# Attention and FFN phases joined into one Block: FFN start overlapped with the attention epilogue, with PSUM, semaphores and SBUF shared between the two

A Trainium2 kernel in raw Bass, reviewed for correctness before it was run.

## The reference

~~~python
import numpy as np
import jax
import jax.numpy as jnp
def _softmax(x, axis=-1):
    return jax.nn.softmax(x, axis=axis)
def _gelu(x):
    return jax.nn.gelu(x, approximate=True)
def _silu(x):
    return jax.nn.silu(x)
def _sigmoid(x):
    return jax.nn.sigmoid(x)
def _layernorm(x, axis=-1, eps=1e-05):
    m = jnp.mean(x, axis=axis, keepdims=True)
    v = jnp.var(x, axis=axis, keepdims=True)
    return (x - m) / jnp.sqrt(v + eps)
def _scatter_add(tgt, idx, src, axis=0):
    return tgt.at[idx].add(src)
def _segment_sum(src, seg, n):
    return jax.ops.segment_sum(src, seg, n)
kernel_name = 'mk_recurrent_d1_jaxref_r8_622ddb'
def setup_inputs(seed: int=0):
    np.random.seed(seed)
    _w = jnp.asarray
    def _L0_attn_setup():
        import jax, jax.numpy as jnp
        import numpy as np
        import math
        B, S, DM = (1, 256, 512)
        H, HKV, HD = (32, 8, 128)
        EPS = 1e-06
        NEG_INF = -1e+30
        def _alibi_slopes(n_heads: int) -> np.ndarray:
            start = 2 ** (-2 ** (-(math.log2(n_heads) - 3)))
            return np.array([start * start ** i for i in range(n_heads)], dtype=np.float32)
        def _rmsnorm(t, w):
            tf = t.astype(jnp.float32)
            inv = jax.lax.rsqrt(jnp.mean(tf * tf, axis=-1, keepdims=True) + EPS)
            return (tf * inv * w).astype(t.dtype)
        key = jax.random.key(seed)
        ks = jax.random.split(key, 5)
        std = 0.02
        return {'x': jax.random.normal(ks[0], (B, S, DM), dtype=jnp.float32), 'Wq': jax.random.normal(ks[1], (H * HD, DM), dtype=jnp.float32) * std, 'Wk': jax.random.normal(ks[2], (HKV * HD, DM), dtype=jnp.float32) * std, 'Wv': jax.random.normal(ks[3], (HKV * HD, DM), dtype=jnp.float32) * std, 'Wo': jax.random.normal(ks[4], (H * HD, DM), dtype=jnp.float32).T * (std / math.sqrt(2 * 32)), 'q_norm_w': jnp.ones((HD,), dtype=jnp.float32), 'k_norm_w': jnp.ones((HD,), dtype=jnp.float32)}
    _L0_attn_in = _L0_attn_setup()
    def _L0_ffn_setup():
        import jax, jax.numpy as jnp
        import numpy as np
        GROUP_SIZE = 128
        def dequantize(imatrix, scales, zeros, group_size, out_dtype):
            rs = jnp.repeat(scales, group_size, axis=0)
            rz = jnp.repeat(zeros, group_size, axis=0)
            return ((imatrix.astype(rs.dtype) - rz.astype(rs.dtype)) * rs).astype(out_dtype)
        key = jax.random.key(seed)
        ks = jax.random.split(key, 10)
        H, I, G = (512, 1792, GROUP_SIZE)
        B, S = (4, 256)
        x = jax.random.normal(ks[0], (B, S, H), dtype=jnp.float32)
        gate_w = jax.random.randint(ks[1], (H, I), 0, 16, dtype=jnp.int32)
        gate_z = jax.random.randint(ks[2], (H // G, I), 0, 16, dtype=jnp.int32)
        gate_s = jax.random.uniform(ks[3], (H // G, I), dtype=jnp.float32) * 0.01
        up_w = jax.random.randint(ks[4], (H, I), 0, 16, dtype=jnp.int32)
        up_z = jax.random.randint(ks[5], (H // G, I), 0, 16, dtype=jnp.int32)
        up_s = jax.random.uniform(ks[6], (H // G, I), dtype=jnp.float32) * 0.01
        down_w = jax.random.randint(ks[7], (I, H), 0, 16, dtype=jnp.int32)
        down_z = jax.random.randint(ks[8], (I // G, H), 0, 16, dtype=jnp.int32)
        down_s = jax.random.uniform(ks[9], (I // G, H), dtype=jnp.float32) * 0.01
        return {'x': x, 'gate_w': gate_w, 'gate_z': gate_z, 'gate_s': gate_s, 'up_w': up_w, 'up_z': up_z, 'up_s': up_s, 'down_w': down_w, 'down_z': down_z, 'down_s': down_s}
    _L0_ffn_in = _L0_ffn_setup()
    _d = {'L0_attn_x': _L0_attn_in['x'], 'L0_attn_Wq': _L0_attn_in['Wq'], 'L0_attn_Wk': _L0_attn_in['Wk'], 'L0_attn_Wv': _L0_attn_in['Wv'], 'L0_attn_Wo': _L0_attn_in['Wo'], 'L0_attn_q_norm_w': _L0_attn_in['q_norm_w'], 'L0_attn_k_norm_w': _L0_attn_in['k_norm_w'], 'L0_ffn_gate_w': _L0_ffn_in['gate_w'], 'L0_ffn_gate_z': _L0_ffn_in['gate_z'], 'L0_ffn_gate_s': _L0_ffn_in['gate_s'], 'L0_ffn_up_w': _L0_ffn_in['up_w'], 'L0_ffn_up_z': _L0_ffn_in['up_z'], 'L0_ffn_up_s': _L0_ffn_in['up_s'], 'L0_ffn_down_w': _L0_ffn_in['down_w'], 'L0_ffn_down_z': _L0_ffn_in['down_z'], 'L0_ffn_down_s': _L0_ffn_in['down_s']}
    _x0 = _d['L0_attn_x']
    _d['L0_attn_x'] = jax.random.normal(jax.random.fold_in(jax.random.key(seed), 1), (1, 1024, 512), dtype=_x0.dtype)
    del _x0
    return _d
def reference(L0_attn_x, L0_attn_Wq, L0_attn_Wk, L0_attn_Wv, L0_attn_Wo, L0_attn_q_norm_w, L0_attn_k_norm_w, L0_ffn_gate_w, L0_ffn_gate_z, L0_ffn_gate_s, L0_ffn_up_w, L0_ffn_up_z, L0_ffn_up_s, L0_ffn_down_w, L0_ffn_down_z, L0_ffn_down_s):
    def _L0_attn_ref(x, Wq, Wk, Wv, Wo, q_norm_w, k_norm_w):
        import jax, jax.numpy as jnp
        import numpy as np
        import math
        B, S, DM = (1, 256, 512)
        H, HKV, HD = (32, 8, 128)
        EPS = 1e-06
        NEG_INF = -1e+30
        def _alibi_slopes(n_heads: int) -> np.ndarray:
            start = 2 ** (-2 ** (-(math.log2(n_heads) - 3)))
            return np.array([start * start ** i for i in range(n_heads)], dtype=np.float32)
        def _rmsnorm(t, w):
            tf = t.astype(jnp.float32)
            inv = jax.lax.rsqrt(jnp.mean(tf * tf, axis=-1, keepdims=True) + EPS)
            return (tf * inv * w).astype(t.dtype)
        b, s, _ = x.shape
        G = H // HKV
        q = (x @ Wq.T).reshape(b, s, H, HD).transpose(0, 2, 1, 3)
        k = (x @ Wk.T).reshape(b, s, HKV, HD).transpose(0, 2, 1, 3)
        v = (x @ Wv.T).reshape(b, s, HKV, HD).transpose(0, 2, 1, 3)
        q = _rmsnorm(q, q_norm_w)
        k = _rmsnorm(k, k_norm_w)
        qg = q.reshape(b, HKV, G, s, HD)
        scores = jnp.einsum('bkgqd,bksd->bkgqs', qg, k) / math.sqrt(HD)
        slopes = jnp.asarray(_alibi_slopes(H)).reshape(HKV, G)
        pos = jnp.arange(s, dtype=jnp.float32)
        rel = pos[None, :] - pos[:, None]
        bias = jnp.where(rel > 0, NEG_INF, slopes[:, :, None, None] * rel)
        attn = jax.nn.softmax(scores + bias[None], axis=-1)
        out = jnp.einsum('bkgqs,bksd->bkgqd', attn, v)
        out = out.reshape(b, H, s, HD).transpose(0, 2, 1, 3).reshape(b, s, H * HD)
        return out @ Wo.T
    def _L0_ffn_ref(x, gate_w, gate_z, gate_s, up_w, up_z, up_s, down_w, down_z, down_s):
        import jax, jax.numpy as jnp
        import numpy as np
        GROUP_SIZE = 128
        def dequantize(imatrix, scales, zeros, group_size, out_dtype):
            rs = jnp.repeat(scales, group_size, axis=0)
            rz = jnp.repeat(zeros, group_size, axis=0)
            return ((imatrix.astype(rs.dtype) - rz.astype(rs.dtype)) * rs).astype(out_dtype)
        dt = x.dtype
        gate_proj = dequantize(gate_w, gate_s, gate_z, GROUP_SIZE, dt)
        up_proj = dequantize(up_w, up_s, up_z, GROUP_SIZE, dt)
        down_proj = dequantize(down_w, down_s, down_z, GROUP_SIZE, dt)
        gate = jax.nn.silu(jnp.dot(x, gate_proj))
        up = jnp.dot(x, up_proj)
        return jnp.dot(gate * up, down_proj)
    x = L0_attn_x
    xn = _layernorm(x, axis=-1)
    s = _L0_attn_ref(xn, L0_attn_Wq, L0_attn_Wk, L0_attn_Wv, L0_attn_Wo, L0_attn_q_norm_w, L0_attn_k_norm_w)
    g = _silu(_L0_ffn_ref(xn, L0_ffn_gate_w, L0_ffn_gate_z, L0_ffn_gate_s, L0_ffn_up_w, L0_ffn_up_z, L0_ffn_up_s, L0_ffn_down_w, L0_ffn_down_z, L0_ffn_down_s))
    x = x + s * g
    return x
_drawn_inputs = setup_inputs
def setup_inputs(seed=0):
    import zlib
    import numpy as np
    out = dict(_drawn_inputs(seed))
    spreads = {'L0_attn_q_norm_w': (1.0, 0.6), 'L0_attn_k_norm_w': (1.0, 0.6)}
    factors = {'L0_attn_Wq': 8.0,
     'L0_attn_Wk': 8.0,
     'L0_attn_Wv': 5.924,
     'L0_attn_Wo': 5.873,
     'L0_ffn_gate_s': 8.0,
     'L0_ffn_up_s': 8.0,
     'L0_ffn_down_s': 8.0}
    for name, (base, spread) in spreads.items():
        noise = np.random.default_rng([zlib.crc32(name.encode()), seed]).standard_normal(out[name].shape)
        drawn = base * np.exp(spread * noise) if base else spread * noise
        out[name] = jnp.asarray(drawn.astype(out[name].dtype))
    for name, factor in factors.items():
        out[name] = (out[name] * factor).astype(out[name].dtype)
    return out
~~~

## The kernel before

This version passed the check below.

Parts that the change does not touch are left out, as marked.

~~~python
from contextlib import ExitStack
import numpy as np
import concourse.bass as bass
from concourse import mybir
F32 = mybir.dt.float32
F32R = mybir.dt.float32r
I32 = mybir.dt.int32
ALU = mybir.AluOpType
ACT = mybir.ActivationFunctionType
P = 128
TOK, DM = 1024, 512
HEADS, GROUPS, HD = 32, 8, 128
PER = HEADS // GROUPS
HID = 1792
QT = TOK // P
KT = DM // P
IT = HID // P
CH = 512
NC = TOK // CH
CT = CH // P
LN_EPS, RMS_EPS = 1e-5, 1e-6
MASKED = -1e30
ROW = 512
TILES = list(range(QT - 1, -1, -1))
BASE = [P if t == 4 else 0 for t in range(QT)]
CUTS = [[(0, 256)], [(0, 256)], [(0, 384)], [(0, 512)], [(0, 384), (384, 256)], [(0, 512), (512, 256)],
        [(0, 512), (512, 384)], [(0, 512), (512, 512)]]
PBUF = [(0, 1024), (1024, 896), (1920, 768), (2688, 640)]
PBUF_COLS = 3328
STEP = 384
DIAG = [2048 + 1664, 2048]
PT_COLS = 2048 + 1664 + 4 * STEP + STEP
# ... lines 33 to 40 left out
LOTS = [(t, n) for t in TILES for n in range(len(parts(t)))]
PARTS = ["ss0"] + LOTS[:LOTS.index((3, 0))] + ["ss1"] + LOTS[LOTS.index((3, 0)):]
LN_PARTS = QT + 1
# ... lines 44 to 53 left out
PRO = ["kv0", "kv1", "kv2", "kv3", "qc1_0"]
FIRST_KV = (["kv0", "kv1"], ["kv2", "kv3"], [], [])
# ... lines 56 to 68 left out
FIRST, STEADY, LAST = group_order(True, False), group_order(False, False), group_order(False, True)
EPI = ["w1", "w3", "v0_0", "w5", "w7", "w0", "w2", "w4", "w6"]
def split_by_act(name):
    return name[0] in "vq"
class Places:
    def __init__(self, kind, g=None):
        self.order = {"pro": PRO, "first": FIRST, "steady": STEADY, "last": LAST, "epi": EPI}[kind]
        hi = lambda names: sum(map(split_by_act, names))
# ... lines 77 to 96 left out
    def bank(self, name):
        return (self.parity + self.order.index(name)) % 2
assert len(STEADY) % 2 == 0
def f(ap):
    return ap.bitcast(F32)
def staging(stage):
    col = lambda n: stage[:, n * CH:(n + 1) * CH]
    loads = {k: (col(n).bitcast(I32), col(n + 1).bitcast(I32), col(n + 2)) for k, n in (("gate", 0), ("up", 3))}
    return loads, {"gate": col(0), "up": col(3)}
def attention(nc, stack, keep, x, wq, wkv, wo, slopes, qkw, mats, down_sc):
    sb = lambda n, shape, dt=F32: stack.enter_context(nc.sbuf_tensor(n, shape, dt))
    sem = lambda n: stack.enter_context(nc.semaphore(n))
    xh, xl, s_acc = keep["xh"], keep["xl"], keep["s"]
    xs = s_acc[:, :].rearrange("p (i n) -> p i n", i=QT)
    sT = s_acc[:, :].rearrange("p (m n) -> p m n", m=KT)
    pt_h, pt_l = sb("pt_h", [P, PT_COLS], F32R), sb("pt_l", [P, PT_COLS], F32R)
    oT_h, oT_l = sb("oT_h", [P, PER, TOK], F32R), sb("oT_l", [P, PER, TOK], F32R)
    kT_h, kT_l = sb("kT_h", [P, TOK], F32R), sb("kT_l", [P, TOK], F32R)
    v_h, v_l = sb("v_h", [P, QT, HD], F32R), sb("v_l", [P, QT, HD], F32R)
    q_h, q_l = sb("q_h", [P, TOK], F32R), sb("q_l", [P, TOK], F32R)
    wq_h, wq_l = sb("wq_h", [P, KT, HD], F32R), sb("wq_l", [P, KT, HD], F32R)
# ... lines 118 to 131 left out
    stats = sb("stats", [P, QT, 6])
    mv = sb("mv", [P, QT, 2])
    var_e = sb("var_e", [P, QT])
    rstd = sb("rstd", [P, QT])
    shift = sb("shift", [P, QT])
    kss, kms, kinv = sb("kss", [P, QT]), sb("kms", [P, QT]), sb("kinv", [P, QT])
    ssum = sb("ssum", [P, QT])
    ms, root, inv, ninv, coef = (sb(n, [P, QT]) for n in ("ms", "root", "inv", "ninv", "coef"))
    low, rsum, rinv = sb("low", [P, QT]), sb("rsum", [P, QT]), sb("rinv", [P, QT])
    S = [stack.enter_context(nc.psum_tensor(f"S{n}", [P, 2 * CH], F32)) for n in range(2)]
    T = [stack.enter_context(nc.psum_tensor(f"T{n}", [P, CH], F32)) for n in range(2)]
    O = [stack.enter_context(nc.psum_tensor(f"O{n}", [P, CH], F32)) for n in range(2)]
    XN_DVE, XN_ACT = (0, 1, 2, 4, 6), (3, 5, 7)
    LN_BANKS = [T[0][:, :], T[1][:, :]] + [S[n // 2][:, n % 2 * CH:(n % 2 + 1) * CH] for n in range(4)]
    x_in = [sem(f"x_in{i}") for i in range(QT)]
    tab_in = sem("tab_in")
    wq_ld, wkv_ld, wo_ld = sem("wq_ld"), sem("wkv_ld"), sem("wo_ld")
    wq_split, wkv_split, wo_split = sem("wq_split"), sem("wkv_split"), sem("wo_split")
    setup, ln_st, ln_mv, ln_var, ln_rstd, ln_shift = (
        sem("setup"), sem("ln_st"), sem("ln_mv"), sem("ln_var"), sem("ln_rstd"), sem("ln_shift"))
    xn_by_dve, xn_by_act = sem("xn_by_dve"), sem("xn_by_act")
    warm, qk_ready = sem("warm"), sem("qk_ready")
    tr_ready, tr_hi, tr_lo = sem("tr_ready"), sem("tr_hi"), sem("tr_lo")
    out_ready, out_hi, out_free = sem("out_ready"), sem("out_hi"), sem("out_free")
    kss_ready, kms_ready, kinv_ready, kn_ready, v_ready = (
        sem("kss_ready"), sem("kms_ready"), sem("kinv_ready"), sem("kn_ready"), sem("v_ready"))
    kt_ready, kt_hi, kt_lo = sem("kt_ready"), sem("kt_hi"), sem("kt_lo")
    ms_ready = sem("ms_ready")
    root_ready, coef_ready = sem("root_ready"), sem("coef_ready")
    bias_ready, scores_ready, logits_ready = sem("bias_ready"), sem("scores_ready"), sem("logits_ready")
    exps_ready, rinv_ready, probs_ready = sem("exps_ready"), sem("rinv_ready"), sem("probs_ready")
    wq_hi, wkv_hi, wo_hi, v_hi_done = sem("wq_hi"), sem("wkv_hi"), sem("wo_hi"), sem("v_hi_done")
    SETUP = 6
# ... lines 165 to 169 left out
        a, w = PBUF[idx % 4]
        return pb[:, a:a + (t + 1) * P]
    def pt_lot(pt, t, n):
        k0, m = parts(t)[n]
        c, ql = t // CT, t % CT
        if k0 == 0 and c == 1:
            return pt[:, 0:4 * CH].rearrange("p (k w) -> p k w", w=CH)[:, :, ql * P:(ql + 1) * P]
        a = DIAG[c] + ql * P
        return pt[:, a:a + m * STEP].rearrange("p (k w) -> p k w", w=STEP)[:, :, 0:P]
    block = stack.enter_context(nc.Block())
    @block.sync
    def _(sp):
        for i in range(QT):
            if i == 4:
                sp.dma_start(wkv_in[:, :, :], wkv[0]).then_inc(wkv_ld, 16)
            sp.dma_start(xs[:, i, :], x[i]).then_inc(x_in[i], 16)
        sp.dma_start(wq_in[:, :, :], wq[0]).then_inc(wq_ld, 16)
        sp.dma_start(sl[:, :], slopes).then_inc(tab_in, 16)
        sp.dma_start(qk_w[:, :], qkw).then_inc(tab_in, 16)
        sp.dma_start(wo_in[:, :], wo[0]).then_inc(wo_ld, 16)
        sp.dma_start(keep["dsc"][:, :, :], down_sc).then_inc(keep["dsc_in"], 16)
        def group(g, last=False):
            for j in range(PER):
# ... lines 193 to 197 left out
                if j == 0 and not last:
                    sp.wait_ge(wkv_split, g + 2)
                    sp.dma_start(wkv_in[:, :, :], wkv[g + 1]).then_inc(wkv_ld, 16)
                if not (last and j == PER - 1):
                    sp.wait_ge(wq_split, h + 1)
                    sp.dma_start(wq_in[:, :, :], wq[h + 1]).then_inc(wq_ld, 16)
                    sp.wait_ge(wo_split, h + 1)
                    sp.dma_start(wo_in[:, :], wo[h + 1]).then_inc(wo_ld, 16)
        def ffn_load(i):
            for k, (w_i, z_i, s_i) in ffn_in.items():
                w, z, s = (m[i] for m in mats[k])
                sp.dma_start(w_i, w).then_inc(ffn_ld[k], 16)
                sp.dma_start(z_i, z.to_broadcast([P, CH])).then_inc(ffn_ld[k], 16)
                sp.dma_start(s_i, s.to_broadcast([P, CH])).then_inc(ffn_ld[k], 16)
        group(0)
        for g in range(1, GROUPS - 1):
            group(g)
        group(GROUPS - 1, last=True)
        for k in ffn_in:
            sp.wait_ge(ffn_ready[k], 1)
        ffn_load(1)
    @block.gpsimd
    def _(pool):
        g_ = nc.gpsimd
        g_.memset(cst[:, 0:1], -0.5).then_inc(setup, 1)
# ... lines 223 to 225 left out
        g_.iota(rel[:, :], pattern=[[1, TOK]], base=-(TOK - P), channel_multiplier=-1,
                allow_small_or_imprecise_dtypes=True).then_inc(setup, 1)
        pool.wait_ge(setup, 5)
        g_.affine_select(out=ident[:, :], in_=ident[:, :], compare_op=ALU.not_equal, fill=1.0, base=0,
                         pattern=[[-1, P]], channel_multiplier=1).then_inc(setup, 1)
        g_.affine_select(out=rel[:, :], in_=rel[:, :], compare_op=ALU.is_ge, fill=MASKED, base=TOK - P,
                         pattern=[[-1, TOK]], channel_multiplier=1).then_inc(setup, 1)
        for c in range(NC):
            a, _, _ = pt_range(c, CT * c + 3)
            for pt in (pt_h, pt_l):
                g_.memset(f(pt[:, a:a + P]), 0.0).then_inc(setup, 1)
        def lo_part(lo, src, hi, hi_done, done, n):
            pool.wait_ge(hi_done, n + 1)
            g_.tensor_tensor(lo, src, f(hi), ALU.subtract).then_inc(done, 1)
        def wq_lo(h):
            lo_part(wq_l[:, :, :], wq_in[:, :, :], wq_h[:, :, :], wq_hi, wq_split, h)
# ... lines 242 to 247 left out
        def norms(h, c):
            cs = slice(c * CT, (c + 1) * CT)
            n = h * 2 + (1 - c)
            pool.wait_ge(ms_ready, n + 1)
            half = lambda k: cst[:, k:k + 1].to_broadcast([P, CT])
            g_.tensor_tensor(inv[:, cs], ms[:, cs], half(0), ALU.pow).then_inc(root_ready, 1)
            pool.wait_ge(root_ready, n * 2 + 1)
            g_.tensor_tensor(root[:, cs], ms[:, cs], inv[:, cs], ALU.mult).then_inc(root_ready, 1)
            g_.tensor_tensor(ninv[:, cs], inv[:, cs], half(2), ALU.mult).then_inc(coef_ready, 1)
            pool.wait_ge(root_ready, n * 2 + 2)
            slope = sl[:, bass.ds(h, 1)] if not isinstance(h, int) else sl[:, h:h + 1]
            g_.tensor_tensor(coef[:, cs], root[:, cs], slope.to_broadcast([P, CT]),
                             ALU.mult).then_inc(coef_ready, 1)
        def bias(h, idx):
            t = TILES[idx]
            c = t // CT
            pool.wait_ge(coef_ready, h * 4 + (2 - c) * 2)
            if idx < 4:
                if not (isinstance(h, int) and h == 0):
                    prev = TILES[idx + 4]
                    pool.wait_ge(tr_ready, part_no(h - 1, last_lot(prev)) + 1)
            else:
                prev = TILES[idx - 4]
                pool.wait_ge(tr_ready, part_no(h, last_lot(prev)) + 1)
            w = (t + 1) * P
            g_.tensor_tensor(pbuf(idx, t), rel[:, TOK - w:TOK], coef[:, t:t + 1].to_broadcast([P, w]),
                             ALU.mult).then_inc(bias_ready, 1)
        def k_inv(g, c):
            cs = slice(c * CT, (c + 1) * CT)
            pool.wait_ge(kms_ready, NC * g + c + 1)
            g_.tensor_tensor(kinv[:, cs], kms[:, cs], cst[:, 0:1].to_broadcast([P, CT]),
                             ALU.pow).then_inc(kinv_ready, 1)
        def k_norm(g, c):
            cs = slice(c * CT, (c + 1) * CT)
            k_inv(g, c)
            pool.wait_ge(kinv_ready, NC * g + c + 1)
            g_.tensor_tensor(kv[:, cs, 0:HD], kv[:, cs, 0:HD],
                             kinv[:, cs].rearrange("p (k o) -> p k o", o=1).to_broadcast([P, CT, HD]),
                             ALU.mult).then_inc(kn_ready, 1)
        def ln_rows(n):
            ts = slice(2 * n, 2 * n + 2)
            pool.wait_ge(ln_var, n + 1)
            g_.tensor_tensor(rstd[:, ts], var_e[:, ts], cst[:, 0:1].to_broadcast([P, 2]), ALU.pow).then_inc(ln_rstd, 1)
            pool.wait_ge(ln_rstd, n + 1)
            if n > 0:
                i = 2 * n + 1
                g_.tensor_scalar(shift[:, i:i + 1], mv[:, i, 0:1], rstd[:, i:i + 1], -1.0, ALU.mult,
                                 ALU.mult).then_inc(ln_shift, 1)
        pool.wait_ge(setup, SETUP + 5)
        ln_rows(0)
        ln_rows(1)
# ... lines 299 to 303 left out
        k_inv(0, 1)
        pool.wait_ge(tab_in, 32)
        norms(0, 1)
        pool.wait_ge(bias_ready, 1)
        bias(0, 1)
        def group(g, kind):
# ... lines 310 to 489 left out
    def _(dve):
# ... lines 491 to 598 left out
        def kT_lo_part(cs):
            v_.scalar_tensor_tensor(out=kT_l[:, cs], in0=S[0][:, cs], scalar=qk[:, 0:1], in1=f(kT_h[:, cs]),
                                    op0=ALU.mult, op1=ALU.subtract).then_inc(kt_lo, 1)
        def project(at, name, unit, begin=False):
            m, c = divmod(unit, NC)
            dst = sT[:, m, c * CH:(c + 1) * CH]
            dve.wait_ge(out_ready, at.n(name))
            if begin:
                v_.tensor_copy(dst, O[at.bank(name)][:, :]).then_inc(out_free, 1)
            else:
                v_.tensor_tensor(dst, O[at.bank(name)][:, :], dst, ALU.add).then_inc(out_free, 1)
        def first_k_norm(c):
            dve.wait_ge(kinv_ready, c + 1)
# ... lines 612 to 621 left out
        dve.wait_ge(wkv_hi, 3)
        v_.tensor_tensor(wkv_l[:, :, :], wkv_in[:, :, :], f(wkv_h[:, :, :]), ALU.subtract).then_inc(wkv_split, 1)
        first_k_norm(1)
        q_lo(pro, "qc1_0")
        mean_sq(0, 1, QT, T[1])
        def group(g, kind):
# ... lines 628 to 633 left out
            for j in range(PER):
# ... lines 635 to 718 left out
                if last and j == 1:
                    for k, (w_i, z_i, _) in ffn_in.items():
                        dve.wait_ge(ffn_ld[k], 48)
                        v_.tensor_tensor(ffn_f[k], w_i, z_i, ALU.subtract).then_inc(ffn_diff[k], 1)
        group(0, "first")
        for g in range(1, GROUPS - 1):
            group(g, "steady")
        group(GROUPS - 1, "last")
        epi = Places("epi")
        normalise(HEADS - 1, 7)
        project(epi, "w1", 1)
        lots(HEADS - 1, 1)
        project(epi, "w3", 3)
        lots(HEADS - 1, 0)
        v_lo(epi, "v0_0", PER - 1)
        for name in EPI[3:]:
            project(epi, name, int(name[1]))
    @block.tensor
    def _(pe):
        mm = nc.tensor.matmul
        def products(out, terms, between=None, done=0):
            n = 0
            for ah, al, bh, bl in terms:
                for a, b in ((ah, bh), (ah, bl), (al, bh)):
                    ins = mm(out, a, b, start=(n == 0), stop=(n == 3 * len(terms) - 1))
                    n += 1
                    for work in (between or {}).get(done + n, ()):
                        work()
            return ins
        def take(at, name):
            first2 = at.order is PRO and at.order.index(name) < 2
            if not first2:
                pe.wait_ge(out_free, at.n(name, more=-1))
            return O[at.bank(name)]
        def lot(h, t, n):
# ... lines 754 to 766 left out
        def scores(h, idx):
            t = TILES[idx]
            if not (isinstance(h, int) and h == 0 and idx < 2):
                pe.wait_ge(logits_ready, h * QT + (idx - 1))
            bank = S[idx % 2]
            qs = slice(t * P, (t + 1) * P)
# ... lines 773 to 783 left out
        def first_scores():
            qs = slice(TOK - P, TOK)
            for k0 in range(0, TOK, CH):
# ... lines 787 to 789 left out
                mm(S[0][:, ks], q_h[:, qs], kT_l[:, ks], start=False, stop=False)
            pe.wait_ge(out_free, pro.n("qc1_0"))
            for k0 in range(0, TOK, CH):
                ks = slice(k0, k0 + CH)
                ins = mm(S[0][:, ks], q_l[:, qs], kT_h[:, ks], start=False, stop=True)
            ins.then_inc(scores_ready, 1)
        def values(at, name, h, wait, between=None):
            c = int(name[1])
            out = take(at, name)
            last_t = c * CT
            pe.wait_ge(tr_lo, part_no(h, last_lot(last_t)) + 1)
            if wait is not None:
                pe.wait_ge(v_ready, wait)
            n = CT * (c + 1)
            for kt in range(n):
                a, w, q0 = pt_range(c, kt)
                o = out[:, q0:q0 + w]
                for i, (v, pt) in enumerate(((v_h, pt_h), (v_h, pt_l), (v_l, pt_h))):
                    ins = mm(o, v[:, kt, :], pt[:, a:a + w], start=(kt + i == 0), stop=(kt == n - 1 and i == 2))
                    for work in (between or {}).get(3 * kt + i + 1, ()):
                        work()
            ins.then_inc(out_ready, 1)
        def q_proj(at, name, h, between=None):
            c = int(name[2])
            out = take(at, name)
            pe.wait_ge(wq_split, h + 1)
            cs = slice(c * CH, (c + 1) * CH)
            products(out[:, :], [(wq_h[:, k, :], wq_l[:, k, :], xh[:, k, cs], xl[:, k, cs]) for k in range(KT)],
                     between).then_inc(out_ready, 1)
        def squares(hi, c, part, bank):
            pe.wait_ge(out_hi, hi)
            pe.wait_ge(tr_lo, part - 1)
            for k in range(CT):
                a = (c * CT + k) * P
                ins = nc.tensor.transpose(bank[:, k * P:(k + 1) * P], sq[:, a:a + P], ident[:, :])
            ins.then_inc(tr_ready, 1)
        def kv_proj(at, name, g, between=None):
            out = take(at, name)
            pe.wait_ge(wkv_split, g + 2)
            for i in range(2):
# ... lines 830 to 832 left out
                ins = products(out[:, i * 2 * HD:(i + 1) * 2 * HD],
                               [(xh[:, k, a:a + P], xl[:, k, a:a + P], wkv_h[:, k, :], wkv_l[:, k, :])
                                for k in range(KT)], between, i * 3 * KT)
            ins.then_inc(out_ready, 1)
        def k_transposes(tiles):
            for k in tiles:
                ins = nc.tensor.transpose(S[0][:, k * P:(k + 1) * P], kv[:, k, 0:HD], ident[:, :])
            ins.then_inc(kt_ready, 1)
        def first_k_transposes(c):
            pe.wait_ge(kn_ready, c + 1)
            k_transposes(range(c * CT, (c + 1) * CT))
        def project(at, name, unit, h0, j0, outputs):
            m, c = divmod(unit, NC)
            out = take(at, name)
            pe.wait_ge(wo_split, h0 + 2)
            pe.wait_ge(out_free, outputs)
            ms_, cs = slice(m * P, (m + 1) * P), slice(c * CH, (c + 1) * CH)
            products(out[:, :], [(wo_h[:, j, ms_], wo_l[:, j, ms_], oT_h[:, j, cs], oT_l[:, j, cs])
                                 for j in (j0, j0 + 1)]).then_inc(out_ready, 1)
        def idle_matmuls(n):
            for _ in range(n):
# ... lines 854 to 865 left out
        def first_kv0():
            out = O[pro.bank("kv0")]
            for i in range(2):
# ... lines 869 to 878 left out
                for k in range(KT):
                    ins = mm(o, xh[:, k, ts], wkv_l[:, k, :], start=False, stop=(k == KT - 1))
            ins.then_inc(out_ready, 1)
            ln_transposes(3)
        pe.wait_ge(warm, 1)
# ... lines 884 to 894 left out
        def group(g, kind):
# ... lines 896 to 900 left out
            else:
                pe.wait_ge(kn_ready, NC * (g + 1))
                pe.wait_ge(logits_ready, g * (PER * QT) - 1)
                k_transposes(range(QT))
            for j in range(PER):
# ... lines 906 to 966 left out
        group(0, "first")
        for g in range(1, GROUPS - 1):
            group(g, "steady")
        group(GROUPS - 1, "last")
        epi = Places("epi")
        v1_split = Places("last", GROUPS - 1).n(f"v1_{PER - 1}")
        def last_unit(name):
            unit = int(name[1])
            project(epi, name, unit, HEADS - 2, 2, v1_split if unit % NC else epi.n("v0_0"))
        last_unit("w1")
        lots(HEADS - 1, 1)
        last_unit("w3")
        lots(HEADS - 1, 0)
        values(epi, "v0_0", HEADS - 1, None)
        for name in EPI[3:]:
            last_unit(name)
def ffn(nc, stack, keep, xT, mats, outT):
    sb = lambda n, shape, dt=F32: stack.enter_context(nc.sbuf_tensor(n, shape, dt))
    sem = lambda n: stack.enter_context(nc.semaphore(n))
    xh, xl = keep["xh"], keep["xl"]
    sT = keep["s"][:, :].rearrange("p (m n) -> p m n", m=KT)
    yT = sb("yT", [P, KT, TOK])
    xt = sb("xt", [P, KT, TOK])
    KIND = ("gate", "up", "down")
    staged, w_f = staging(keep["stage"])
    staged["down"] = sb("down_in", [P, CH], I32)[:, :], sb("down_z", [P, CH], I32)[:, :]
    w_f["down"] = sb("down_f", [P, CH])[:, :]
    w_h = {k: [sb(f"{k}_h{n}", [P, CH], F32R)[:, :] for n in range(k != "down", 2)] for k in KIND}
    w_l = {k: [sb(f"{k}_l{n}", [P, CH], F32R)[:, :] for n in range(k != "down", 2)] for k in KIND}
    for n, k in enumerate(KIND[:2]):
        w_h[k].insert(0, keep["w0_h"][:, n * CH:(n + 1) * CH])
        w_l[k].insert(0, keep["w0_l"][:, n * CH:(n + 1) * CH])
    dsc = keep["dsc"]
    sg = [sb(f"sg{c}", [P, CH]) for c in range(NC)]
    hid = [sb(f"hid{c}", [P, CH]) for c in range(NC)]
    h_h = [sb(f"h_h{n}", [P, TOK], F32R) for n in range(2)]
    h_l = [sb(f"h_l{n}", [P, TOK], F32R) for n in range(2)]
    gate_ps = [stack.enter_context(nc.psum_tensor(f"gate_ps{c}", [P, CH], F32)) for c in range(NC)]
    up_ps = [stack.enter_context(nc.psum_tensor(f"up_ps{c}", [P, CH], F32)) for c in range(NC)]
    y_ps = [stack.enter_context(nc.psum_tensor(f"y_ps{n}", [P, CH], F32)) for n in range(4)]
    UNITS = KT * NC
    UNIT = [(m, c) for c in range(NC) for m in range(KT)]
    LAST = [(i, u) for half in (range(0, 4), range(4, 8)) for i in (IT - 2, IT - 1) for u in half]
    POOL_UNITS = 6
    ld, w_diff, w_hi, w_ready = ({k: keep[f"{k}_{n}"] for k in KIND} for n in ("ld", "diff", "w_hi", "w_ready"))
    w_scaled = {k: keep[f"{k}_scaled"] for k in KIND[:2]}
    dsc_in, xt_in = keep["dsc_in"], sem("xt_in")
    gate_ready, up_ready, sg_ready, hid_ready = sem("gate_ready"), sem("up_ready"), sem("sg_ready"), sem("hid_ready")
    h_hi, h_lo, y_ready, y_added = sem("h_hi"), sem("h_lo"), sem("y_ready"), sem("y_added")
    silu_ready, prod_ready, fin_by_pool, stored = sem("silu_ready"), sem("prod_ready"), sem("fin_by_pool"), sem("stored")
    fin_by_dve = sem("fin_by_dve")
    def silu_ps(n):
        banks = (gate_ps[0], up_ps[0]) if n < 4 else (gate_ps[0], up_ps[0], gate_ps[1], up_ps[1])
        return banks[n % len(banks)][:, :]
    block = stack.enter_context(nc.Block())
    LOADS = {"gate": 3, "up": 3, "down": 2}
    @block.sync
    def _(sp):
        def load(k, i, first=False):
            if not first:
                sp.wait_ge(w_ready[k], i)
            sp.dma_start(staged[k][0], mats[k][0][i]).then_inc(ld[k], 16)
            sp.dma_start(staged[k][1], mats[k][1][i].to_broadcast([P, CH])).then_inc(ld[k], 16)
            if k != "down":
                sp.dma_start(staged[k][2], mats[k][2][i].to_broadcast([P, CH])).then_inc(ld[k], 16)
        load("down", 0, first=True)
        sp.dma_start(xt[:, :, :], xT).then_inc(xt_in, 16)
        load("down", 1)
        with sp.Fori(2, IT) as i:
            for k in KIND:
                load(k, i)
        for n, (m, c) in enumerate(UNIT):
            if n < POOL_UNITS:
                sp.wait_ge(fin_by_pool, n + 1)
            else:
                sp.wait_ge(fin_by_dve, n - POOL_UNITS + 1)
            sp.dma_start(outT[:, m, c * CH:(c + 1) * CH], xt[:, m, c * CH:(c + 1) * CH]).then_inc(stored, 16)
        sp.wait_ge(stored, 16 * UNITS)
    @block.gpsimd
    def _(pool):
        g_ = nc.gpsimd
        def scale(k, i):
            pool.wait_ge(w_diff[k], i + 1)
            g_.tensor_tensor(w_f[k], w_f[k], staged[k][2], ALU.mult).then_inc(w_scaled[k], 1)
        def weights(k, i, b):
            pool.wait_ge(w_hi[k], i + 1)
            g_.tensor_tensor(w_l[k][b][:, :], w_f[k], f(w_h[k][b][:, :]), ALU.subtract
                             ).then_inc(w_ready[k], 1)
        def hidden_lo(i, c, b):
            cs = slice(c * CH, (c + 1) * CH)
            pool.wait_ge(h_hi, i * NC + (c + 1))
            g_.tensor_tensor(h_l[b][:, cs], hid[c][:, :], f(h_h[b][:, cs]), ALU.subtract).then_inc(h_lo, 1)
        def step(i, b, first=False, last=False):
            if not last:
                scale("gate", i + 1)
                scale("up", i + 1)
            if not first:
                hidden_lo(i, 0, b)
            if not last:
                weights("gate", i + 1, 1 - b)
                weights("up", i + 1, 1 - b)
            if first:
                weights("down", i, b)
                hidden_lo(i, 0, b)
            hidden_lo(i, 1, b)
            if not last:
                weights("down", i + 1, 1 - b)
        step(0, 0, first=True)
        step(1, 1)
        with pool.Fori(1, IT // 2 - 1) as p:
            step(p * 2, 0)
            step(p * 2 + 1, 1)
        step(IT - 2, 0)
        step(IT - 1, 1, last=True)
        pool.wait_ge(xt_in, 16)
        for n, (m, c) in enumerate(UNIT[:POOL_UNITS]):
            cs = slice(c * CH, (c + 1) * CH)
            pool.wait_ge(prod_ready, n + 1)
            g_.tensor_tensor(xt[:, m, cs], xt[:, m, cs], yT[:, m, cs], ALU.add).then_inc(fin_by_pool, 1)
    @block.scalar
    def _(act):
        a_ = nc.scalar
        def weights(k, i, b, wait=None):
            act.wait_ge(w_diff[k] if k == "down" else w_scaled[k], i + 1)
            if wait is not None:
                act.wait_ge(*wait)
            a_.activation(w_h[k][b][:, :], w_f[k], ACT.Copy).then_inc(w_hi[k], 1)
        def silu_y(n):
            m, c = UNIT[n]
            act.wait_ge(y_added, UNITS * (IT - 2) + LAST.index((IT - 1, n)) + 1)
            if 2 <= n < 6:
                act.wait_ge(prod_ready, n - 1)
            a_.activation(silu_ps(n), yT[:, m, c * CH:(c + 1) * CH], ACT.Silu).then_inc(silu_ready, 1)
        def step(i, b, first=False, last=False):
            if first:
# ... lines 1102 to 1104 left out
            for c in range(NC):
                cs = slice(c * CH, (c + 1) * CH)
                act.wait_ge(gate_ready, i * NC + (c + 1))
                if not first:
                    act.wait_ge(hid_ready, i * NC + (c - 1))
                a_.activation(sg[c][:, :], gate_ps[c][:, :], ACT.Silu).then_inc(sg_ready, 1)
                if last and c == 1:
                    for n in range(3):
                        silu_y(n)
                act.wait_ge(hid_ready, i * NC + (c + 1))
                if not (first):
                    act.wait_ge(y_ready, (i - 1) * UNITS)
                a_.activation(h_h[b][:, cs], hid[c][:, :], ACT.Copy).then_inc(h_hi, 1)
                if last:
                    continue
                if c == 0 and not first:
                    weights("gate", i + 1, 1 - b, (gate_ready, i * NC))
                    weights("up", i + 1, 1 - b, (up_ready, i * NC))
                elif c == 1:
                    weights("down", i + 1, 1 - b, None if first else (y_ready, i * UNITS))
        step(0, 0, first=True)
        step(1, 1)
        with act.Fori(1, IT // 2 - 1) as p:
            step(p * 2, 0)
            step(p * 2 + 1, 1)
        step(IT - 2, 0)
        step(IT - 1, 1, last=True)
        for n in range(3, UNITS):
            silu_y(n)
    @block.vector
    def _(dve):
        v_ = nc.vector
        def hidden(i, c, first=False):
            dve.wait_ge(sg_ready, i * NC + (c + 1))
            dve.wait_ge(up_ready, i * NC + (c + 1))
            if not first:
                dve.wait_ge(h_lo, i * NC + (c - 1))
            v_.tensor_tensor(hid[c][:, :], sg[c][:, :], up_ps[c][:, :], ALU.mult).then_inc(hid_ready, 1)
        def add(i, units):
            for u in units:
# ... lines 1145 to 1148 left out
                if isinstance(i, int) and i == 0:
                    v_.tensor_scalar(dst, y_ps[u % 4][:, :], sc, None, ALU.mult).then_inc(y_added, 1)
                    continue
                dve.wait_ge(y_added, (i - 1) * UNITS + (u + 1))
                v_.scalar_tensor_tensor(out=dst, in0=y_ps[u % 4][:, :], scalar=sc, in1=dst, op0=ALU.mult,
                                        op1=ALU.add).then_inc(y_added, 1)
        def diff(i, kinds):
            for k in kinds:
                dve.wait_ge(ld[k], i * (16 * LOADS[k]) + 16 * LOADS[k])
                if not (isinstance(i, int) and i == 0):
                    dve.wait_ge(w_ready[k], i)
                v_.tensor_tensor(w_f[k], staged[k][0], staged[k][1], ALU.subtract).then_inc(w_diff[k], 1)
        def step(i, first=False, last=False):
            if first:
                diff(i + 1, KIND[:2])
                diff(i, KIND[2:])
            hidden(i, 0, first)
            if not (first or last):
                diff(i + 1, KIND[:2])
            if not first:
                add(i - 1, range(0, 4))
            hidden(i, 1, first)
            if not first:
                add(i - 1, range(4, 8))
# ... lines 1173 to 1209 left out
        for n, (m, c) in enumerate(UNIT[POOL_UNITS:], POOL_UNITS):
            cs = slice(c * CH, (c + 1) * CH)
            dve.wait_ge(prod_ready, n + 1)
            v_.tensor_tensor(xt[:, m, cs], silu_ps(n), xt[:, m, cs], ALU.add).then_inc(fin_by_dve, 1)
    @block.tensor
    def _(pe):
        mm = nc.tensor.matmul
        def gate_up(i, c, b, first=False, kinds=KIND[:2]):
            cs = slice(c * CH, (c + 1) * CH)
            for k, ps, ready, free in (("gate", gate_ps, gate_ready, sg_ready), ("up", up_ps, up_ready, hid_ready)):
# ... lines 1220 to 1222 left out
                if not first:
                    pe.wait_ge(free, i * NC + (c - 1))
                n = 0
                for kt in range(KT):
# ... lines 1227 to 1230 left out
                ins.then_inc(ready, 1)
        def y_units(i, b, units, first=False, place=None):
            pe.wait_ge(w_ready["down"], i + 1)
            for u in units:
                m, c = UNIT[u]
                ms_, cs = slice(m * P, (m + 1) * P), slice(c * CH, (c + 1) * CH)
                pe.wait_ge(h_lo, i * NC + (1 + c))
                if place is not None:
                    pe.wait_ge(y_added, (IT - 2) * UNITS + place + (u - units[0]) - 3)
                elif not (first and u < 4):
                    pe.wait_ge(y_added, i * UNITS + (u - 3))
                out = y_ps[u % 4][:, :]
                mm(out, w_h["down"][b][:, ms_], h_h[b][:, cs], start=True, stop=False)
                mm(out, w_h["down"][b][:, ms_], h_l[b][:, cs], start=False, stop=False)
                mm(out, w_l["down"][b][:, ms_], h_h[b][:, cs], start=False, stop=True).then_inc(y_ready, 1)
        gate_up(0, 0, 0, first=True)
        gate_up(0, 1, 0, first=True)
        gate_up(1, 0, 1)
        y_units(0, 0, range(0, 4), first=True)
        gate_up(1, 1, 1)
        y_units(0, 0, range(4, 8))
        with pe.Fori(1, IT // 2 - 1) as p:
            for b in range(2):
                i = p * 2 + b
                gate_up(i, 0, b)
                y_units(i - 1, 1 - b, range(0, 4))
# ... lines 1257 to 1269 left out
        y_units(IT - 1, 1, range(4, 8), place=12)
def program(nc, x, xT, wq, wkv, wo, slopes, qkw, gate, up, down, down_sc, outT):
    with ExitStack() as keep_stack:
        keep_stack.enter_context(nc.sbuf_tensor("front", [P, 224], F32))
        keep = {
            "xh": keep_stack.enter_context(nc.sbuf_tensor("xh", [P, KT, TOK], F32R)),
            "xl": keep_stack.enter_context(nc.sbuf_tensor("xl", [P, KT, TOK], F32R)),
            "s": keep_stack.enter_context(nc.sbuf_tensor("s_acc", [P, KT * TOK], F32)),
        }
        keep["stage"] = keep_stack.enter_context(nc.sbuf_tensor("stage", [P, 6 * CH], F32))
        for n in ("w0_h", "w0_l"):
            keep[n] = keep_stack.enter_context(nc.sbuf_tensor(n, [P, 2 * CH], F32R))
        keep["dsc"] = keep_stack.enter_context(nc.sbuf_tensor("dsc", [P, IT, KT], F32))
        keep_stack.enter_context(nc.sbuf_tensor("pad", [P, ROW - IT * KT], F32))
        keep["dsc_in"] = keep_stack.enter_context(nc.semaphore("dsc_in"))
        for k in ("gate", "up", "down"):
            for n in ("ld", "diff", "scaled", "w_hi", "w_ready"):
                keep[f"{k}_{n}"] = keep_stack.enter_context(nc.semaphore(f"{k}_{n}"))
        with ExitStack() as stack:
            attention(nc, stack, keep, x, wq, wkv, wo, slopes, qkw, {"gate": gate, "up": up}, down_sc)
        with ExitStack() as stack:
            ffn(nc, stack, keep, xT, {"gate": gate, "up": up, "down": down}, outT)
def alibi_slopes():
    start = 2 ** (-2 ** (-(np.log2(HEADS) - 3)))
    return np.array([start * start ** i for i in range(HEADS)], dtype=np.float32)
def kernel(**inputs):
    import concourse.bacc as bacc
    from concourse.bass_utils import run_bass_kernel_spmd
    a = {n: np.asarray(v) for n, v in inputs.items()}
    put = np.ascontiguousarray
    x = a["L0_attn_x"].reshape(TOK, DM)
# ... lines 1301 to 1320 left out
    d = {n: nc.dram_tensor(f"in_{n}", v.shape, mybir.dt.from_np(v.dtype), kind="ExternalInput").ap()
         for n, v in arrays.items()}
    outT = nc.dram_tensor("outT", (P, KT, TOK), F32, kind="ExternalOutput").ap()
# ... lines 1324 to 1330 left out
~~~

## The change

The two phases used to run in separate Blocks, so every engine stopped at the boundary between them. This version opens one Block for both. The PSUM tensors and the semaphores that cross the boundary live in the outer stack. The FFN's first gate products and its second weight differences are issued inside the attention epilogue. Waits on `out_ready` (last value product), `out_free` (all outputs drained) and `logits_ready` guard the SBUF and PSUM that the FFN takes over, and `yT` and `xt` are allocated last so that they land on the buffers freed last.

~~~diff
--- before.py
+++ after.py
@@ -102,11 +102,11 @@
 def staging(stage):
     col = lambda n: stage[:, n * CH:(n + 1) * CH]
     loads = {k: (col(n).bitcast(I32), col(n + 1).bitcast(I32), col(n + 2)) for k, n in (("gate", 0), ("up", 3))}
     return loads, {"gate": col(0), "up": col(3)}
-def attention(nc, stack, keep, x, wq, wkv, wo, slopes, qkw, mats, down_sc):
+def attention(nc, stack, keep, block, x, wq, wkv, wo, slopes, qkw, mats, down_sc):
     sb = lambda n, shape, dt=F32: stack.enter_context(nc.sbuf_tensor(n, shape, dt))
-    sem = lambda n: stack.enter_context(nc.semaphore(n))
+    sem = lambda n: keep["stack"].enter_context(nc.semaphore(n))
     xh, xl, s_acc = keep["xh"], keep["xl"], keep["s"]
     xs = s_acc[:, :].rearrange("p (i n) -> p i n", i=QT)
     sT = s_acc[:, :].rearrange("p (m n) -> p m n", m=KT)
     pt_h, pt_l = sb("pt_h", [P, PT_COLS], F32R), sb("pt_l", [P, PT_COLS], F32R)
@@ -137,11 +137,9 @@
     kss, kms, kinv = sb("kss", [P, QT]), sb("kms", [P, QT]), sb("kinv", [P, QT])
     ssum = sb("ssum", [P, QT])
     ms, root, inv, ninv, coef = (sb(n, [P, QT]) for n in ("ms", "root", "inv", "ninv", "coef"))
     low, rsum, rinv = sb("low", [P, QT]), sb("rsum", [P, QT]), sb("rinv", [P, QT])
-    S = [stack.enter_context(nc.psum_tensor(f"S{n}", [P, 2 * CH], F32)) for n in range(2)]
-    T = [stack.enter_context(nc.psum_tensor(f"T{n}", [P, CH], F32)) for n in range(2)]
-    O = [stack.enter_context(nc.psum_tensor(f"O{n}", [P, CH], F32)) for n in range(2)]
+    S, T, O = keep["S"], keep["T"], keep["O"]
     XN_DVE, XN_ACT = (0, 1, 2, 4, 6), (3, 5, 7)
     LN_BANKS = [T[0][:, :], T[1][:, :]] + [S[n // 2][:, n % 2 * CH:(n % 2 + 1) * CH] for n in range(4)]
     x_in = [sem(f"x_in{i}") for i in range(QT)]
     tab_in = sem("tab_in")
@@ -151,9 +149,9 @@
         sem("setup"), sem("ln_st"), sem("ln_mv"), sem("ln_var"), sem("ln_rstd"), sem("ln_shift"))
     xn_by_dve, xn_by_act = sem("xn_by_dve"), sem("xn_by_act")
     warm, qk_ready = sem("warm"), sem("qk_ready")
     tr_ready, tr_hi, tr_lo = sem("tr_ready"), sem("tr_hi"), sem("tr_lo")
-    out_ready, out_hi, out_free = sem("out_ready"), sem("out_hi"), sem("out_free")
+    out_ready, out_hi, out_free = keep["out_ready"], sem("out_hi"), keep["out_free"]
     kss_ready, kms_ready, kinv_ready, kn_ready, v_ready = (
         sem("kss_ready"), sem("kms_ready"), sem("kinv_ready"), sem("kn_ready"), sem("v_ready"))
     kt_ready, kt_hi, kt_lo = sem("kt_ready"), sem("kt_hi"), sem("kt_lo")
     ms_ready = sem("ms_ready")
@@ -175,9 +173,8 @@
         if k0 == 0 and c == 1:
             return pt[:, 0:4 * CH].rearrange("p (k w) -> p k w", w=CH)[:, :, ql * P:(ql + 1) * P]
         a = DIAG[c] + ql * P
         return pt[:, a:a + m * STEP].rearrange("p (k w) -> p k w", w=STEP)[:, :, 0:P]
-    block = stack.enter_context(nc.Block())
     @block.sync
     def _(sp):
         for i in range(QT):
             if i == 4:
@@ -730,10 +727,14 @@
         lots(HEADS - 1, 1)
         project(epi, "w3", 3)
         lots(HEADS - 1, 0)
         v_lo(epi, "v0_0", PER - 1)
-        for name in EPI[3:]:
+        for name, k in zip(EPI[3:], ("gate", "up", None, None, None)):
             project(epi, name, int(name[1]))
+            if k is not None:
+                dve.wait_ge(ffn_ld[k], 2 * 48)
+                dve.wait_ge(ffn_ready[k], 1)
+                v_.tensor_tensor(ffn_f[k], ffn_in[k][0], ffn_in[k][1], ALU.subtract).then_inc(ffn_diff[k], 1)
     @block.tensor
     def _(pe):
         mm = nc.tensor.matmul
         def products(out, terms, between=None, done=0):
@@ -972,22 +973,32 @@
         v1_split = Places("last", GROUPS - 1).n(f"v1_{PER - 1}")
         def last_unit(name):
             unit = int(name[1])
             project(epi, name, unit, HEADS - 2, 2, v1_split if unit % NC else epi.n("v0_0"))
+        def first_gate(c):
+            pe.wait_ge(ffn_ready["gate"], 1)
+            pe.wait_ge(logits_ready, HEADS * QT - 1)
+            cs = slice(c * CH, (c + 1) * CH)
+            w = [(keep["w0_h"][:, k * P:(k + 1) * P], keep["w0_l"][:, k * P:(k + 1) * P]) for k in range(KT)]
+            products(S[0][:, cs], [(w[k][0], w[k][1], xh[:, k, cs], xl[:, k, cs]) for k in range(KT)]
+                     ).then_inc(keep["gate_ready"], 1)
         last_unit("w1")
         lots(HEADS - 1, 1)
         last_unit("w3")
         lots(HEADS - 1, 0)
+        first_gate(0)
         values(epi, "v0_0", HEADS - 1, None)
         for name in EPI[3:]:
             last_unit(name)
-def ffn(nc, stack, keep, xT, mats, outT):
+        first_gate(1)
+        pe.wait_ge(logits_ready, HEADS * QT)
+    epi = Places("epi")
+    return epi.n("v0_0"), epi.n(EPI[-1])
+def ffn(nc, stack, keep, block, last_pv, outputs, xT, mats, outT):
     sb = lambda n, shape, dt=F32: stack.enter_context(nc.sbuf_tensor(n, shape, dt))
     sem = lambda n: stack.enter_context(nc.semaphore(n))
     xh, xl = keep["xh"], keep["xl"]
     sT = keep["s"][:, :].rearrange("p (m n) -> p m n", m=KT)
-    yT = sb("yT", [P, KT, TOK])
-    xt = sb("xt", [P, KT, TOK])
     KIND = ("gate", "up", "down")
     staged, w_f = staging(keep["stage"])
     staged["down"] = sb("down_in", [P, CH], I32)[:, :], sb("down_z", [P, CH], I32)[:, :]
     w_f["down"] = sb("down_f", [P, CH])[:, :]
@@ -1000,26 +1011,27 @@
     sg = [sb(f"sg{c}", [P, CH]) for c in range(NC)]
     hid = [sb(f"hid{c}", [P, CH]) for c in range(NC)]
     h_h = [sb(f"h_h{n}", [P, TOK], F32R) for n in range(2)]
     h_l = [sb(f"h_l{n}", [P, TOK], F32R) for n in range(2)]
-    gate_ps = [stack.enter_context(nc.psum_tensor(f"gate_ps{c}", [P, CH], F32)) for c in range(NC)]
-    up_ps = [stack.enter_context(nc.psum_tensor(f"up_ps{c}", [P, CH], F32)) for c in range(NC)]
-    y_ps = [stack.enter_context(nc.psum_tensor(f"y_ps{n}", [P, CH], F32)) for n in range(4)]
+    yT = sb("yT", [P, KT, TOK])
+    xt = sb("xt", [P, KT, TOK])
+    gate_ps, up_ps = ([keep["S"][n][:, c * CH:(c + 1) * CH] for c in range(NC)] for n in range(2))
+    y_ps = keep["T"] + keep["O"]
     UNITS = KT * NC
     UNIT = [(m, c) for c in range(NC) for m in range(KT)]
     LAST = [(i, u) for half in (range(0, 4), range(4, 8)) for i in (IT - 2, IT - 1) for u in half]
     POOL_UNITS = 6
     ld, w_diff, w_hi, w_ready = ({k: keep[f"{k}_{n}"] for k in KIND} for n in ("ld", "diff", "w_hi", "w_ready"))
     w_scaled = {k: keep[f"{k}_scaled"] for k in KIND[:2]}
     dsc_in, xt_in = keep["dsc_in"], sem("xt_in")
-    gate_ready, up_ready, sg_ready, hid_ready = sem("gate_ready"), sem("up_ready"), sem("sg_ready"), sem("hid_ready")
+    gate_ready, up_ready, sg_ready, hid_ready = keep["gate_ready"], sem("up_ready"), sem("sg_ready"), sem("hid_ready")
     h_hi, h_lo, y_ready, y_added = sem("h_hi"), sem("h_lo"), sem("y_ready"), sem("y_added")
     silu_ready, prod_ready, fin_by_pool, stored = sem("silu_ready"), sem("prod_ready"), sem("fin_by_pool"), sem("stored")
     fin_by_dve = sem("fin_by_dve")
     def silu_ps(n):
         banks = (gate_ps[0], up_ps[0]) if n < 4 else (gate_ps[0], up_ps[0], gate_ps[1], up_ps[1])
         return banks[n % len(banks)][:, :]
-    block = stack.enter_context(nc.Block())
+    out_ready, out_free = keep["out_ready"], keep["out_free"]
     LOADS = {"gate": 3, "up": 3, "down": 2}
     @block.sync
     def _(sp):
         def load(k, i, first=False):
@@ -1028,9 +1040,11 @@
             sp.dma_start(staged[k][0], mats[k][0][i]).then_inc(ld[k], 16)
             sp.dma_start(staged[k][1], mats[k][1][i].to_broadcast([P, CH])).then_inc(ld[k], 16)
             if k != "down":
                 sp.dma_start(staged[k][2], mats[k][2][i].to_broadcast([P, CH])).then_inc(ld[k], 16)
+        sp.wait_ge(out_ready, last_pv)
         load("down", 0, first=True)
+        sp.wait_ge(out_free, outputs)
         sp.dma_start(xt[:, :, :], xT).then_inc(xt_in, 16)
         load("down", 1)
         with sp.Fori(2, IT) as i:
             for k in KIND:
@@ -1056,9 +1070,9 @@
             cs = slice(c * CH, (c + 1) * CH)
             pool.wait_ge(h_hi, i * NC + (c + 1))
             g_.tensor_tensor(h_l[b][:, cs], hid[c][:, :], f(h_h[b][:, cs]), ALU.subtract).then_inc(h_lo, 1)
         def step(i, b, first=False, last=False):
-            if not last:
+            if not (first or last):
                 scale("gate", i + 1)
                 scale("up", i + 1)
             if not first:
                 hidden_lo(i, 0, b)
@@ -1070,8 +1084,11 @@
                 hidden_lo(i, 0, b)
             hidden_lo(i, 1, b)
             if not last:
                 weights("down", i + 1, 1 - b)
+        scale("gate", 1)
+        scale("up", 1)
+        pool.wait_ge(out_ready, last_pv)
         step(0, 0, first=True)
         step(1, 1)
         with pool.Fori(1, IT // 2 - 1) as p:
             step(p * 2, 0)
@@ -1121,8 +1138,9 @@
                     weights("gate", i + 1, 1 - b, (gate_ready, i * NC))
                     weights("up", i + 1, 1 - b, (up_ready, i * NC))
                 elif c == 1:
                     weights("down", i + 1, 1 - b, None if first else (y_ready, i * UNITS))
+        act.wait_ge(out_ready, last_pv)
         step(0, 0, first=True)
         step(1, 1)
         with act.Fori(1, IT // 2 - 1) as p:
             step(p * 2, 0)
@@ -1159,9 +1177,8 @@
                     dve.wait_ge(w_ready[k], i)
                 v_.tensor_tensor(w_f[k], staged[k][0], staged[k][1], ALU.subtract).then_inc(w_diff[k], 1)
         def step(i, first=False, last=False):
             if first:
-                diff(i + 1, KIND[:2])
                 diff(i, KIND[2:])
             hidden(i, 0, first)
             if not (first or last):
                 diff(i + 1, KIND[:2])
@@ -1242,10 +1259,11 @@
                 out = y_ps[u % 4][:, :]
                 mm(out, w_h["down"][b][:, ms_], h_h[b][:, cs], start=True, stop=False)
                 mm(out, w_h["down"][b][:, ms_], h_l[b][:, cs], start=False, stop=False)
                 mm(out, w_l["down"][b][:, ms_], h_h[b][:, cs], start=False, stop=True).then_inc(y_ready, 1)
-        gate_up(0, 0, 0, first=True)
-        gate_up(0, 1, 0, first=True)
+        gate_up(0, 0, 0, first=True, kinds=("up",))
+        gate_up(0, 1, 0, first=True, kinds=("up",))
+        pe.wait_ge(out_free, outputs)
         gate_up(1, 0, 1)
         y_units(0, 0, range(0, 4), first=True)
         gate_up(1, 1, 1)
         y_units(0, 0, range(4, 8))
@@ -1275,8 +1293,9 @@
             "xh": keep_stack.enter_context(nc.sbuf_tensor("xh", [P, KT, TOK], F32R)),
             "xl": keep_stack.enter_context(nc.sbuf_tensor("xl", [P, KT, TOK], F32R)),
             "s": keep_stack.enter_context(nc.sbuf_tensor("s_acc", [P, KT * TOK], F32)),
         }
+        keep["stack"] = keep_stack
         keep["stage"] = keep_stack.enter_context(nc.sbuf_tensor("stage", [P, 6 * CH], F32))
         for n in ("w0_h", "w0_l"):
             keep[n] = keep_stack.enter_context(nc.sbuf_tensor(n, [P, 2 * CH], F32R))
         keep["dsc"] = keep_stack.enter_context(nc.sbuf_tensor("dsc", [P, IT, KT], F32))
@@ -1284,12 +1303,17 @@
         keep["dsc_in"] = keep_stack.enter_context(nc.semaphore("dsc_in"))
         for k in ("gate", "up", "down"):
             for n in ("ld", "diff", "scaled", "w_hi", "w_ready"):
                 keep[f"{k}_{n}"] = keep_stack.enter_context(nc.semaphore(f"{k}_{n}"))
+        keep["out_ready"] = keep_stack.enter_context(nc.semaphore("out_ready"))
+        for n, cols in (("S", 2 * CH), ("T", CH), ("O", CH)):
+            keep[n] = [keep_stack.enter_context(nc.psum_tensor(f"{n}{i}", [P, cols], F32)) for i in range(2)]
+        keep["gate_ready"], keep["out_free"] = (keep_stack.enter_context(nc.semaphore(n)) for n in ("gate_ready", "out_free"))
+        block = keep_stack.enter_context(nc.Block())
         with ExitStack() as stack:
-            attention(nc, stack, keep, x, wq, wkv, wo, slopes, qkw, {"gate": gate, "up": up}, down_sc)
+            last_pv, outputs = attention(nc, stack, keep, block, x, wq, wkv, wo, slopes, qkw, {"gate": gate, "up": up}, down_sc)
         with ExitStack() as stack:
-            ffn(nc, stack, keep, xT, {"gate": gate, "up": up, "down": down}, outT)
+            ffn(nc, stack, keep, block, last_pv, outputs, xT, {"gate": gate, "up": up, "down": down}, outT)
 def alibi_slopes():
     start = 2 ** (-2 ** (-(np.log2(HEADS) - 3)))
     return np.array([start * start ** i for i in range(HEADS)], dtype=np.float32)
 def kernel(**inputs):
~~~

## The check

The check is the build for the chip, then a run in the instruction-level simulator with its race detector on. The run must end, and the outputs must be finite and agree with the reference within bounds. The ways it can end:

A. it passes
B. a data race: two accesses to the same memory (SBUF, PSUM or DRAM) that nothing orders, a PSUM bank conflict among them
C. a semaphore race: a wait that different increments can meet, or an increment or clear that is not ordered with a wait and can change what the wait sees
D. deadlock or hang: instructions wait on each other for ever, whether the build finds the cycle, the simulator stops, or the run times out
E. NaN or inf turns up in an output or on the way
F. wrong values: finite, but they differ from the reference by more than the check allows
G. a read of memory that was never written or still holds another tile's data, or an access out of bounds
H. the build refuses the kernel: no space, an operand or instruction that the hardware rules do not allow, or a check of the builder such as low-precision accumulation
I. the chip stops the program with an error

## The review, before the run

The Block boundary used to order every engine's compute between the phases. Each reuse now has to be ordered by a wait, and each wait needs enough increments.

**SBUF reuse (fp32 columns from the start of the stack).**
- Attention holds `pt_h` 0–5632, `pt_l` 5632–11264, `oT_h` 11264–15360, `oT_l` 15360–19456, then `kT_h`.
- The FFN places its down staging and weights at 0–5632, `sg`, `hid`, `h_h` and `h_l` at 5632–11776, `yT` at 11776–15872 and `xt` at 15872–19968.
- The weights and hidden buffers lie over `pt_*`, whose last reader is `values(epi, "v0_0", ...)`. SP, Pool and ACT wait for `out_ready >= last_pv`. DVE inherits that order through `ld["down"]` and `sg_ready`. Safe.
- `h_l[1]` overlaps 512 columns of `oT_h[:, 0]`. Those belong to the j0=0 projections, which PE issues before the epilogue. Safe.
- `yT` and `xt` lie over `oT_*` and part of `kT_h`. They are ordered by `wait_ge(out_free, outputs)` on PE and SP. That is the right condition, provided the count is reached.

**PSUM.**
- `gate_ps` is S[0]. `logits_ready >= 255` frees head 31, idx 6, its last user.
- `up_ps` is S[1], guarded by `logits_ready >= 256`.
- `y_ps` is T plus O. T is freed by the `tr_lo` wait in `values`, and O by `out_free >= outputs`.
- All eight banks are held once.

**Stage buffer.** DVE's early difference waits for `ffn_ld >= 96` and `ffn_ready >= 1`, the same conditions as the removed `diff(1, KIND[:2])`. `scale("gate", 1)` then finds `w_diff` at 2. `gate_ready` reaches 2 through `first_gate(0)` and `first_gate(1)`, so the later waits still count correctly.

**Placement of `first_gate(0)`.** It needs `ffn_ready["gate"]` before `v0_0`. DVE makes the difference at j == 1 of the last group. The matching ACT and Pool lines are left out, but nothing shown makes them depend on `v0_0`.

**Count of `out_free`: the place that deserves the least trust.**
- `EPI` is `["w1", "w3", "v0_0", "w5", "w7", "w0", "w2", "w4", "w6"]`, nine names. `EPI[3:]` therefore has six: w5, w7, w0, w2, w4, w6.
- The PE side still runs `for name in EPI[3:]: last_unit(name)`, six projections.
- The DVE side now runs `for name, k in zip(EPI[3:], ("gate", "up", None, None, None))`. The tuple has five entries, and `zip` stops at the shorter one.
- DVE therefore drains w5, w7, w0, w2 and w4, and never calls `project(epi, "w6", 6)`. The last `out_free` increment is missing, and so is unit 6's final addition into `sT`.
- `outputs = epi.n(EPI[-1])` is the number of w6, and each output gives one `out_free`. The semaphore ends at `outputs - 1`.

**Who waits for it.**
- PE issues w6 without trouble, since `take` asks only that outputs up to two places back are drained. It runs `first_gate(1)` and the two up products, then stops for ever at `pe.wait_ge(out_free, outputs)`.
- SP stops at `sp.wait_ge(out_free, outputs)` before the `xt` load, so `load("down", 1)` is never issued either.
- ACT then waits for `gate_ready >= 3`, and DVE and Pool wait for products that PE never issues. No later instruction increments `out_free`.
- In the old code the DVE loop covered all six names, and no one waited for the full total.

If the waits were absent, the missing unit would give wrong values. With the waits the run cannot get that far. The accesses before the stall look ordered, so a race report is unlikely to come first.

**Numerics, shapes and build.** `products` in `first_gate` uses the same three-term split on `w0_h` and `w0_l` slices. Slicing an AP again with `[:, :]` is fine. Semaphore names do not collide.

Chances: A 2%, B 2%, C 1%, D 92%, E 0%, F 1%, G 0%, H 2%, I 0%.

Forecast: D

## The result

The version deadlocked.

~~~text
DeadlockException: Deadlock detected!
simulate(): machine quiescent with 14 timeline(s) still parked — deadlock:
  core 0 I-15546: parked on SemWait { wait: SyncWait { sync_type: semaphore, id: 118, ant_name: Some("out_free"), wait_mode: sem_ge_imm, wait_value: Some(288), wait_reg: None }, receive_overhead_ns: 0 }
  core 0 I-15611: parked on SemWait { wait: SyncWait { sync_type: semaphore, id: 114, ant_name: Some("down_w_hi"), wait_mode: sem_ge_imm, wait_value: Some(2), wait_reg: None }, receive_overhead_ns: 35 }
  core 0 I-15613: parked on DeviceAcquire { device: Engine { engine: Pool, component: WAIT_STAGE }, role: OTHER, parts: DeviceParts { mask: 65535, mode: 0 } }
  core 0 I-15615: parked on DeviceAcquire { device: Engine { engine: Pool, component: WAIT_STAGE }, role: OTHER, parts: DeviceParts { mask: 65535, mode: 0 } }
  core 0 I-15617: parked on DeviceAcquire { device: Engine { engine: Pool, component: WAIT_STAGE }, role: OTHER, parts: DeviceParts { mask: 65535, mode: 0 } }
  core 0 I-15619: parked on DeviceAcquire { device: Engine { engine: Pool, component: WAIT_STAGE }, role: OTHER, parts: DeviceParts { mask: 65535, mode: 0 } }
  core 0 I-15621: parked on DeviceAcquire { device: Engine { engine: Pool, component: WAIT_STAGE }, role: OTHER, parts: DeviceParts { mask: 65535, mode: 0 } }
  core 0 I-15623: parked on DeviceAcquire { device: Engine { engine: Pool, component: WAIT_STAGE }, role: OTHER, parts: DeviceParts { mask: 65535, mode: 0 } }
  core 0 I-15625: parked on DeviceAcquire { device: Engine { engine: Pool, component: WAIT_STAGE }, role: OTHER, parts: DeviceParts { mask: 65535, mode: 0 } }
  core 0 I-15627: parked on DeviceAcquire { device: Engine { engine: Pool, component: WAIT_STAGE }, role: OTHER, parts: DeviceParts { mask: 65535, mode: 0 } }
  core 0 I-15730: parked on SemWait { wait: SyncWait { sync_type: semaphore, id: 112, ant_name: Some("down_diff"), wait_mode: sem_ge_imm, wait_value: Some(2), wait_reg: None }, receive_overhead_ns: 8 }
  core 0 I-15732: parked on DeviceAcquire { device: Engine { engine: Activation, component: WAIT_STAGE }, role: OTHER, parts: DeviceParts { mask: 65535, mode: 0 } }
  core 0 I-15897: parked on SemWait { wait: SyncWait { sync_type: semaphore, id: 111, ant_name: Some("down_ld"), wait_mode: sem_ge_imm, wait_value: Some(64), wait_reg: None }, receive_overhead_ns: 11 }
  core 0 I-16314: parked on SemWait { wait: SyncWait { sync_type: semaphore, id: 118, ant_name: Some("out_free"), wait_mode: sem_ge_imm, wait_value: Some(288), wait_reg: None }, receive_overhead_ns: 12 }
[cut]
~~~

## The repair

A later version passed the same check. Against the failing version:

~~~diff
--- before.py
+++ after.py
@@ -722,19 +722,19 @@
             group(g, "steady")
         group(GROUPS - 1, "last")
         epi = Places("epi")
         normalise(HEADS - 1, 7)
         project(epi, "w1", 1)
         lots(HEADS - 1, 1)
         project(epi, "w3", 3)
         lots(HEADS - 1, 0)
         v_lo(epi, "v0_0", PER - 1)
-        for name, k in zip(EPI[3:], ("gate", "up", None, None, None)):
+        for name, k in zip(EPI[3:], (None, "gate", "up", None, None, None)):
             project(epi, name, int(name[1]))
             if k is not None:
                 dve.wait_ge(ffn_ld[k], 2 * 48)
                 dve.wait_ge(ffn_ready[k], 1)
                 v_.tensor_tensor(ffn_f[k], ffn_in[k][0], ffn_in[k][1], ALU.subtract).then_inc(ffn_diff[k], 1)
     @block.tensor
     def _(pe):
         mm = nc.tensor.matmul
         def products(out, terms, between=None, done=0):
~~~

## Why

The fault is one line on DVE in the attention epilogue: `for name, k in zip(EPI[3:], ("gate", "up", None, None, None)):`.

`EPI` has nine names, so `EPI[3:]` has six: w5, w7, w0, w2, w4, w6. The tuple has five entries, and Python's `zip` stops at the shorter argument without complaint. DVE therefore emits `project(epi, name, int(name[1]))` for w5, w7, w0, w2 and w4 only. The unit for w6 is never drained, so one `then_inc(out_free, 1)` and one addition into `sT` do not exist in the program.

PE's own loop, `for name in EPI[3:]:` with `last_unit(name)`, still has six trips. The count that attention returns, `epi.n(EPI[-1])`, is the number of w6. Both new waits use it: `sp.wait_ge(out_free, outputs)` and `pe.wait_ge(out_free, outputs)`. The tool prints their wait value as 288. No instruction on any engine supplies the missing increment. The message does not print the value reached; by this count it is 287.

In code order the parked waits fit this:
- SP has issued `load("down", 0, first=True)` and stands at its `out_free` wait (288), before the `xt` load and `load("down", 1)`.
- PE has issued w6, `first_gate(1)` and the up products of trip 0, and stands at the other `out_free` wait (288).
- DVE stands at `down_ld` >= 64. In `diff` that is i = 1 for "down", 1·32 + 32, which only `load("down", 1)` can reach.
- ACT stands at `down_diff` >= 2, in `weights("down", i + 1, ...)` of trip 0. DVE would supply that after its load wait.
- Pool stands at `down_w_hi` >= 2, in `weights("down", i + 1, 1 - b)` of trip 0. ACT would supply that.

So Pool waits for ACT, ACT for DVE, DVE for SP, and SP and PE for an increment that was never emitted. This is a missing signal, not a circular order. The `DeviceAcquire` lines are later Pool and Activation instructions queued behind the first one on each engine.

The repair makes the tuple `(None, "gate", "up", None, None, None)`. Its length is now six, so w6 is drained, `out_free` reaches 288 and both waits pass. It is a cure: it also restores the unit's addition to `sT`, which would have been missing had the waits merely been lowered.

Putting `None` first also moves the two early differences one place later, behind w7 and w0. That move has nothing to do with the deadlock. In the failing run Pool had already passed `scale("gate", 1)` and `scale("up", 1)`, which need both differences, so their old placement did not block. Appending a sixth `None` at the end should therefore have been enough; not run.

## On a chip

The fault would hang a chip too: the program holds no instruction that gives the last `out_free` increment, so SP and PE would wait without end. This rests on the code and on the Trainium skill's page "Debugging Trainium Hangs", which names unsatisfiable semaphore waits as a kernel-level cause of a hang; no chip run is shown.

## The review in hindsight

The review was right, and the step that decided it was counting both arguments of the `zip`: six names in `EPI[3:]` against five entries in the tuple. It then matched the missing `out_free` increment to the two new waits on the full total.

One detail was wrong. The review said "ACT then waits for `gate_ready >= 3`, and DVE and Pool wait for products that PE never issues". The run shows ACT at `down_diff` >= 2, DVE at `down_ld` >= 64 and Pool at `down_w_hi` >= 2. All three trace back to SP, not to PE.

The review had already noted that `load("down", 1)` is never issued, but it did not follow that to `diff(1, ["down"])` on DVE and on to `weights("down", 1, ...)` on ACT and Pool. On ACT and Pool those come at the end of trip 0, before any wait on trip 1 products; the DVE line is among those left out, and the run shows DVE parked at it. The forecast did not depend on it.

## What to carry to other kernels

When a loop over work items is paired with a side list through `zip`, count both lengths: a short list drops the last items silently, and no Python error or builder check showed it here. When producer and consumer loops stand on different engines, compare their trip counts after any edit to one of them. A new wait on the total of a semaphore needs every increment, so add up all the increments that are really emitted when such a wait is introduced.
